# A change to a kernel

A Trainium2 kernel in raw Bass. Each change is traced through the code before it is run; then its result is given, and at the end why.

## The inputs

From the reference program:

~~~python
kernel_name = 'mk_adaln_d2_jaxref_r8_444a40'
~~~

The reference program's inputs, by name, type and shape:

~~~text
L0_attn_x: float32 [4, 1024, 128]
L0_attn_Wq: float32 [128, 128]
L0_attn_bq: float32 [128]
L0_attn_Wk: float32 [128, 128]
L0_attn_bk: float32 [128]
L0_attn_Wv: float32 [128, 128]
L0_attn_bv: float32 [128]
L0_attn_Wo: float32 [128, 128]
L0_attn_bo: float32 [128]
L0_attn_m: float32 [16]
L0_ffn_gate_weight: float32 [8, 128]
L0_ffn_gate_up_proj: float32 [8, 256, 128]
L0_ffn_down_proj: float32 [8, 128, 128]
L0_ffn_similarity_matrix: float32 [8, 8]
L0_c: float32 [4, 128]
L0_wmod: float32 [128, 768]
L1_attn_mask: int32 [2, 256]
L1_attn_q_w: float32 [128, 128]
L1_attn_q_b: float32 [128]
L1_attn_k_w: float32 [128, 128]
L1_attn_k_b: float32 [128]
L1_attn_v_w: float32 [128, 128]
L1_attn_v_b: float32 [128]
L1_attn_out_w: float32 [128, 128]
L1_attn_out_b: float32 [128]
L1_ffn_Wg: float32 [128, 8]
L1_ffn_W1: float32 [8, 128, 512]
L1_ffn_b1: float32 [8, 512]
L1_ffn_W2: float32 [8, 512, 128]
L1_ffn_b2: float32 [8, 128]
L1_c: float32 [4, 128]
L1_wmod: float32 [128, 768]
~~~

## The kernel

This version passes the check below. Parts that the changes do not touch are left out, as marked.

~~~python
import math
from contextlib import ExitStack
import concourse.bass as bass
from concourse import mybir
ALU = mybir.AluOpType
ACT = mybir.ActivationFunctionType
# ... lines 7 to 12 stand in the diff
H, DH = 16, 8
E = 8
F1 = 512
FC = F1 // P
N = B * S
T = N // P
GT = 4
GN = GT * P
G = T // GT
BG = S // GN
# ... lines 23 to 31 left out
KT = S // P
# ... lines 33 to 36 left out
ds = bass.ds
class Chain:
    def __init__(self, eng, sem, base=0):
        self.eng, self.sem, self.base, self.n = eng, sem, base, 0
    def add(self, ins):
        ins.then_inc(self.sem, 1)
        self.n += 1
    def wait(self):
        self.eng.wait_ge(self.sem, self.base + self.n)
    def link(self, ins):
        self.add(ins)
        self.wait()
def wait_pos(eng, sem, value):
    if not (isinstance(value, int) and value <= 0):
        eng.wait_ge(sem, value)
class Kernel:
    def __init__(self, nc, ctx, ins, out):
        self.nc, self.ctx, self.ins, self.out = nc, ctx, ins, out
        self.X = self.sb("X", [P, T, D])
        self.HT = self.sb("HT", [P, N])
        self.MV = self.sb("MV", [P, T, 2])
        self.bstats = self.sb("bstats", [P, GT, 6])
# ... lines 59 to 63 left out
        self.mv4 = self.sb("mv4", [P, GT, 2])
        self.kvmask = self.sb("kvmask", [P, P])
        self.mark = self.sb("mark", [P, 1])
        self.gated = self.sb("gated", [P, 2, GT, D])
        self.ident = self.sb("ident", [P, P])
        self.identb = self.sb("identb", [P, P], BF16)
# ... lines 70 to 75 stand in the diff
    def sb(self, name, shape, dt=F32):
        return self.ctx.enter_context(self.nc.sbuf_tensor(name, shape, dt))
    def sem(self, name):
# ... lines 79 to 94 stand in the diff
        nc = self.nc
        nc.vector.tensor_scalar(self.std[:], self.MV[:, :, 1], LN_EPS, None, ALU.add).then_inc(s_var, 1)
        dve.wait_ge(s_std, 1)
        chain.link(nc.vector.reciprocal(self.rstd[:], self.std[:]))
        chain.link(nc.vector.scalar_tensor_tensor(out=self.nmr[:], in0=self.MV[:, :, 0], scalar=-1.0, in1=self.rstd[:],
                                                  op0=ALU.mult, op1=ALU.mult))
# ... lines 101 to 113 left out
    def modulate(self, dst, src, layer, which, b):
        return self.nc.scalar.activation(dst, src, ACT.Identity, scale=self.modv[:, layer, 2 * which + 1, ds(b, 1)],
                                         bias=self.modv[:, layer, 2 * which, ds(b, 1)])
    def gate(self, y, layer, which, b, slot=0):
        g = self.gate_row[:, layer, ds(b, 1), which, :].broadcast_to([P, GT, D])
        return self.nc.vector.tensor_tensor(self.gated[:, slot], y, g, ALU.mult)
    def add_gated(self, tile0, slot=0, eng=None):
        x = self.X[:, ds(tile0, GT), :]
        return (eng or self.nc.vector).tensor_tensor(x, x, self.gated[:, slot], ALU.add)
def psum(nc, stack, name, n, cols=512):
    return [stack.enter_context(nc.psum_tensor(f"{name}{i}", [P, cols], F32)) for i in range(n)]
def row_of(ap, n):
    return bass.AP(ap.tensor, 0, [[0, P], [1, n]])
def phase_setup(k, bufs):
    nc, ins = k.nc, k.ins
    s_load, s_chain, s_silu, s_spread, s_sig, s_mod, s_zero = k.sems("set", "load chain silu spread sig mod zero")
    Q, K, Vs, zero_rows = bufs
    with ExitStack() as ph:
        def tmp(name, shape):
            return ph.enter_context(nc.sbuf_tensor(name, shape, F32))
# ... lines 134 to 139 left out
        loads = [(cT[:, 0, :], ins["L0_cT"]), (cT[:, 1, :], ins["L1_cT"]),
                 (wmod[0][:], ins["L0_wmod"]), (wmod[1][:], ins["L1_wmod"]),
                 (k.ident[:], consts[:, 0:P]), (headmask[:], consts[:, P:2 * P]), (k.rank[:], consts[:, 2 * P:2 * P + E]),
                 (k.eye8[:], consts[:, 2 * P + E:2 * P + E + E * E].rearrange("p (i j) -> p i j", i=E)),
                 (m_col[:], bass.AP(ins["L0_attn_m"].tensor, 0, [[1, H], [0, DH], [1, 1]]))]
        xv = ins["L0_attn_x"].rearrange("b (t p) d -> p (b t) d", p=P)
        loads += [(k.X[:, g * GT:(g + 1) * GT, :], xv[:, g * GT:(g + 1) * GT, :]) for g in range(G)]
        with nc.Block() as block:
            @block.sync
            def _(sp):
                for dst, src in loads:
                    sp.dma_start(dst, src).then_inc(s_load, 16)
            @block.gpsimd
            def _(pool):
                chain = Chain(pool, s_zero)
                chain.link(nc.gpsimd.memset(K[:].bitcast(U32), 0))
                chain.link(nc.gpsimd.memset(Q[:].bitcast(U32), 0))
                chain.link(nc.gpsimd.memset(zero_rows[:].bitcast(U32), 0))
                chain.link(nc.gpsimd.memset(Vs[:], 1.0))
                for par in range(2):
                    chain.link(nc.gpsimd.memset(K[64 * par + 32:64 * par + 64, :, :, par, :], -1.0))
            @block.scalar
            def _(act):
                act.wait_ge(s_load, 16 * len(loads))
                nc.scalar.activation(m_sig[:, 0:1], m_col[:], ACT.Sigmoid).then_inc(s_sig, 1)
                nc.scalar.activation(cs[:], cT[:], ACT.Silu).then_inc(s_silu, 1)
                act.wait_ge(s_sig, 1)
                nc.scalar.activation(m_sig[:, 1:2], m_sig[:, 0:1], ACT.Exp, scale=-math.log(S)).then_inc(s_sig, 1)
            @block.tensor
            def _(pe):
                pe.wait_ge(s_silu, 1)
                for layer in range(2):
                    for i, j in enumerate((0, 1, 3, 4)):
                        at = (layer * 4 + i) * B
                        nc.tensor.matmul(p_col[:, at:at + B], wmod[layer][:, j * D:(j + 1) * D], cs[:, layer, :], start=True, stop=True)
                pe.wait_ge(s_spread, 1)
                for layer in range(2):
                    for b in range(B):
                        for i, j in enumerate((2, 5)):
                            at = (b % 2) * 2 * D + i * D
# ... lines 180 to 183 left out
            def _(dve):
                chain = Chain(dve, s_chain)
# ... lines 186 to 191 stand in the diff
                    chain.wait()
                    k.stats(chain, g * GT)
                dve.wait_ge(s_sig, 2)
                chain.add(nc.vector.tensor_scalar(k.kvmask[:], headmask[:], m_sig[:, 1:2], None, ALU.mult))
# ... lines 196 to 207 left out
def phase_linear_attention(k):
    nc, ins = k.nc, k.ins
    s_w, s_var, s_std, s_chain, s_xn, s_xT, s_hT, s_qkv, s_biased, s_sq, s_sum, s_root, s_unit = k.sems(
        "la", "w var std chain xn xT hT qkv biased sq sum root unit")
    s_kv, s_kvT, s_g, s_gm, s_qT, s_qTs, s_o, s_gated, s_x = k.sems("la2", "kv kvT g gm qT qTs o gated x")
    RING = 3
    with ExitStack() as ph:
        def tmp(name, shape):
            return ph.enter_context(nc.sbuf_tensor(name, shape, F32))
# ... lines 217 to 223 left out
        loads = [(w_qkv[:, i * D:(i + 1) * D], ins[f"L0_attn_W{n}"]) for i, n in enumerate("qkv")]
        loads += [(b_qkv[:, i * D:(i + 1) * D], row_of(ins[f"L0_attn_b{n}"], D)) for i, n in enumerate("qkv")]
        loads += [(w_o[:], ins["L0_attn_Wo"]), (b_o[:], ins["L0_attn_bo"].unsqueeze(0))]
        with nc.Block() as block:
            @block.sync
            def _(sp):
                for dst, src in loads:
                    sp.dma_start(dst, src).then_inc(s_w, 16)
# ... lines 232 to 268 left out
                def turn(g):
                    pe.wait_ge(s_xn, g + 1)
                    wait_pos(pe, s_hT, g)
                    k.transpose_group(p_x, g % 2).then_inc(s_xT, 1)
                def project(g):
                    pe.wait_ge(s_hT, g + 1)
                    for t in range(GT):
                        n = g * GT + t
                        wait_pos(pe, s_biased, n - 2)
                        nc.tensor.matmul(p_qkv[n % 3][:, 0:3 * D], k.hT[:, g % 2, t * P:(t + 1) * P], w_qkv[:],
                                         start=True, stop=True).then_inc(s_qkv, 1)
# ... lines 280 to 318 left out
            def _(pool):
                for g in range(G):
                    pool.wait_ge(s_gated, g + 1)
                    k.add_gated(g * GT, g % 2, nc.gpsimd).then_inc(s_x, 1)
            @block.vector
            def _(dve):
# ... lines 325 to 327 left out
                for i in range(G + 4):
# ... lines 329 to 347 left out
                    if 1 <= i <= G:
# ... lines 349 to 353 left out
                        nc.vector.tensor_tensor(qk, qk, iv, ALU.mult).then_inc(s_unit, 1)
                    if 3 <= i < G + 3:
                        g = i - 3
                        dve.wait_ge(s_o, g + 1)
                        wait_pos(dve, s_x, g - 1)
                        k.gate(p_o[:, :].rearrange("p (t d) -> p t d", t=GT), 0, 0, g // BG, g % 2).then_inc(s_gated, 1)
                    if i >= 4:
                        dve.wait_ge(s_x, i - 3)
                        k.stats(chain, (i - 4) * GT)
                        chain.wait()
def top_two(k, dve, chain, act_sems, scr, guard):
    nc = k.nc
    s_shift, s_exp = act_sems
    p, first, second, cand, v1, v2, r = (scr[n] for n in ("p", "first", "second", "cand", "v1", "v2", "r"))
# ... lines 368 to 371 left out
    nc.vector.tensor_tensor(p[:], p[:], wide(v1), ALU.subtract).then_inc(s_shift, 1)
# ... lines 373 to 385 left out
    chain.link(nc.vector.tensor_scalar(r[:], r[:], guard[1], None, guard[0]))
    chain.link(nc.vector.reciprocal(r[:], r[:]))
    chain.link(nc.vector.tensor_tensor(v1[:], v1[:], r[:], ALU.mult))
    chain.link(nc.vector.tensor_tensor(v2[:], v2[:], r[:], ALU.mult))
# ... lines 390 to 400 stand in the diff
        w_gate = tmp("w_gate", [P, E])
        scr = {n: tmp(n, [P, T, E]) for n in ("p", "first", "second", "cand")}
        scr |= {n: tmp(n, [P, T]) for n in ("v1", "v2", "r")}
# ... lines 404 to 409 stand in the diff
            used, prim, best, move = tmp("used", [P, E]), tmp("prim", [P, E]), tmp("best", [P, E]), tmp("move", [P, E])
            eq, far = tmp("eq", [P, E, E]), tmp("far", [P, E])
            route, routeT = tmp("route", [P, E, E]), tmp("routeT", [P, E, E])
            spread = tmp("spread", [P, T, E, E])
            mine.append((sim[:], bass.AP(ins["L0_ffn_similarity_matrix"].tensor, 0, [[0, P], [E, E], [1, E]])))
        with nc.Block() as block:
            @block.sync
            def _(sp):
                for dst, src in mine:
                    sp.dma_start(dst, src).then_inc(s_w, 16)
                for dst, src, s in loads:
                    sp.dma_start(dst, src).then_inc(s, 16)
            @block.scalar
            def _(act):
                k.norm_act(act, s_var, s_std)
# ... lines 425 to 432 stand in the diff
                def logits(g):
                    pe.wait_ge(s_hT, g + 1)
# ... lines 435 to 442 left out
                        logits(g - 1)
                logits(G - 1)
# ... lines 445 to 450 stand in the diff
                k.norm_dve(dve, chain, s_var, s_std)
                for g in range(G):
                    wait_pos(dve, s_xT, g - 1)
                    for t in range(GT):
                        last = k.normalise(g * GT + t, t, g % 2)
                    last.then_inc(s_xn, 1)
# ... lines 457 to 463 stand in the diff
                dve.wait_ge(s_prim, 2)
                chain.link(nc.vector.tensor_scalar(prim[:], p_c[:, 0:E], 0.5, None, ALU.is_gt))
                chain.link(nc.vector.tensor_scalar(far[:], prim[:], -1.0, NEG, ALU.add, ALU.mult))
                dve.wait_ge(s_w, 16 * len(mine))
# ... lines 468 to 480 left out
                chain.link(nc.vector.tensor_tensor(route[:], route[:], move[:].unsqueeze(2).broadcast_to([P, E, E]), ALU.mult))
                chain.link(nc.vector.tensor_tensor(route[:], route[:], k.eye8[:], ALU.add))
                chain.link(nc.vector.tensor_copy(routeT[:], route[:].rearrange("p i j -> p j i")))
# ... lines 484 to 563 stand in the diff
        "qkv", "w var std chain xn xT hT proj full rest v vs split")
    s_store = k.sems("qkv_store", "0 1")
    with ExitStack() as ph:
        def tmp(name, shape, dt=F32):
            return ph.enter_context(nc.sbuf_tensor(name, shape, dt))
        w = {n: tmp(f"w_{n}", [P, D]) for n in "qkv"}
        bias = tmp("bias_qk", [P, 2])
# ... lines 571 to 575 left out
        loads = [(w[n][:], ins[f"L1_attn_{n}_wT"]) for n in "qkv"]
# ... lines 577 to 582 left out
        with nc.Block() as block:
            @block.sync
            def _(sp):
                for dst, src in loads:
                    sp.dma_start(dst, src).then_inc(s_w, 16)
                for b in range(B):
                    for i, (dram, order) in enumerate(((q_dram, Q_PARTS), (k_dram, K_PARTS))):
                        sp.wait_ge(s_split, 2 * ((b + 1) * BG - 1) + i + 1)
                        for t, n in enumerate(order):
                            sp.dma_start(dram[t][:, b * S:(b + 1) * S], part[:, b % 2, i, n, :]).then_inc(s_store[b % 2], 16)
                for slot in range(2):
                    sp.wait_ge(s_store[slot], stores * B // 2)
            @block.scalar
            def _(act):
# ... lines 597 to 625 left out
                def turn(g):
                    pe.wait_ge(s_xn, g + 1)
                    wait_pos(pe, s_hT, g - 1)
                    k.transpose_group(p_x[g % 2], g % 2).then_inc(s_xT, 1)
# ... lines 630 to 671 left out
def phase_attention(k, V, C, q_dram, k_dram, bufs):
    nc = k.nc
    s_top, s_max, s_mparts, s_mT, s_mrows, s_mdma, s_qk, s_exp, s_v, s_pv, s_o, s_oT, s_c, s_chain, s_recip = k.sems(
        "at", "top max mparts mT mrows mdma qk exp v pv o oT c chain recip")
    s_slot = k.sems("at_slot", "0 1 2 3")
    Q, K, Vs, zero_rows = bufs
    with ExitStack() as ph:
        def tmp(name, shape, dt=F32):
            return ph.enter_context(nc.sbuf_tensor(name, shape, dt))
# ... lines 681 to 688 left out
        p_t = psum(nc, ph, "p_t", 1)[0]
# ... lines 690 to 692 left out
        with nc.Block() as block:
# ... lines 694 to 733 left out
                def step(base, c, last):
                    j = base * CYCLE + c
                    if c % 2 == 0 and (not last or c + 2 < CYCLE):
                        wait_pos(pool, s_pv, KT * j)
                        values(base, c + 2)
# ... lines 739 to 842 left out
            def _(dve):
# ... lines 844 to 848 left out
                def parts(base, c):
# ... lines 850 to 860 left out
                    nc.vector.tensor_tensor(view[:, :, :, :, 2], heads(rest), view[:, :, :, :, 1], ALU.subtract).then_inc(s_mparts, 1)
                def normalise(base, c):
# ... lines 863 to 867 left out
                    tile0 = base_batch(base, c) * KT + (c % 2) * GT
                    at = quad(c) * 4 * DH
                    dst = C[:, ds(tile0, GT), at:at + 4 * DH].rearrange("p t (h d) -> p t h d", h=4)
                    nc.vector.tensor_tensor(dst, o[:, :, :, 0:DH],
                                            recip[:].rearrange("p (t h) -> p t h", t=GT).unsqueeze(3).broadcast_to([P, GT, 4, DH]),
                                            ALU.mult).then_inc(s_c, 1)
                def step(base, c, last):
# ... lines 875 to 882 left out
                for c in range(2):
                    for n in range(TOPS):
                        tops(0, c, n)
                    if c == 0:
# ... lines 887 to 893 stand in the diff
        def tmp(name, shape):
            return ph.enter_context(nc.sbuf_tensor(name, shape, F32))
        w_o, b_o = tmp("w_o1", [P, D]), tmp("b_o1", [1, D])
        p_c, p_o = psum(nc, ph, "p_c", 2), psum(nc, ph, "p_o1", 2)
        with nc.Block() as block:
            @block.sync
# ... lines 900 to 905 stand in the diff
                    act.wait_ge(s_cT, g + 1)
                    wait_pos(act, s_o, g - 1)
                    nc.scalar.activation(k.hT[:, g % 2, :], p_c[g % 2][:, :], ACT.Copy).then_inc(s_cTs, 1)
            @block.tensor
            def _(pe):
                def turn(g):
                    wait_pos(pe, s_cTs, g - 1)
                    for t in range(GT):
                        last = nc.tensor.transpose(p_c[g % 2][:, t * P:(t + 1) * P], C[:, g * GT + t, :], k.ident[:])
                    last.then_inc(s_cT, 1)
                def project(g):
                    pe.wait_ge(s_cTs, g + 1)
                    wait_pos(pe, s_gated, g - 1)
# ... lines 919 to 923 left out
                pe.wait_ge(s_w, 32)
# ... lines 925 to 930 left out
            def _(dve):
                chain = Chain(dve, s_chain)
                for g in range(G):
                    dve.wait_ge(s_o, g + 1)
                    k.gate(p_o[g % 2][:, :].rearrange("p (t d) -> p t d", t=GT), 1, 0, g // BG).then_inc(s_gated, 1)
                    dve.wait_ge(s_gated, g + 1)
# ... lines 937 to 951 stand in the diff
                with sp.Fori(0, G) as g:
                    sp.wait_ge(s_res, g + 1)
                    sp.dma_start(out_v[:, ds(g * GT, GT), :], k.X[:, ds(g * GT, GT), :]).then_inc(s_out, 16)
# ... lines 955 to 1035 stand in the diff
            bufs = (tensor(attn, "Q", [P, QUADS, 2, S], BF16),
                    tensor(attn, "K", [P, QUADS, 2, 2, S], BF16),
                    tensor(attn, "Vs", [P, 2, KT, 4, 32]),
                    tensor(attn, "zero_rows", [3, 2, S], BF16))
            V = tensor(attn, "V", [P, T, D])
# ... lines 1041 to 1061 stand in the diff
    from concourse.bass_utils import run_bass_kernel_spmd
    a = {n: np.asarray(v) for n, v in inputs.items()}
# ... lines 1064 to 1084 left out
~~~

## The check

Each version is built for the chip and then run in the instruction-level simulator with its race detector on. The run must end, and the outputs must be finite and agree with the reference within bounds. A version can fail by a data race, a semaphore race, a deadlock, NaN or inf, wrong values, a read of memory that it has not written, or a refusal by the build. The simulator fills memory that was never written with NaN and refuses most reads of bytes that still belong to an earlier tile.

## Change 1, to the kernel above

~~~diff
--- before.py
+++ after.py
@@ -7,6 +7,7 @@
 AX_X = mybir.AxisListType.X
 F32 = mybir.dt.float32
 BF16 = mybir.dt.bfloat16
+F32R = mybir.dt.float32r
 U32 = mybir.dt.uint32
 P = 128
 B, S, D = 4, 1024, 128
@@ -70,6 +71,8 @@
         self.ones = self.sb("ones", [P, P])
         self.rank = self.sb("rank", [P, E])
         self.eye8 = self.sb("eye8", [P, E, E])
+        self.pick = self.sb("pick", [2 * E, E, P], F32R)
+        self.WT = self.sb("WT", [2 * E, N], F32R)
         self.modv = self.sb("modv", [P, 2, 4, B])
         self.gate_row = self.sb("gate_row", [P, 2, B, 2, D])
         self.wts = self.sb("wts", [P, T, E])
@@ -79,16 +82,19 @@
         return self.ctx.enter_context(self.nc.semaphore(name))
     def sems(self, tag, names):
         return [self.sem(f"{tag}_{n}") for n in names.split()]
-    def stats(self, chain, tile0, x=None):
+    def stats(self, chain, tile0, loop=False):
         nc = self.nc
-        for t in range(GT):
-            chain.add(nc.vector.bn_stats(self.bstats[:, t, :], self.X[:, tile0 + t, :] if x is None else x[:, t, :]))
-        chain.wait()
-        if x is not None:
+        if loop:
             nc.vector.memset(self.mark[:], 0.0)
         for t in range(GT):
-            chain.add(nc.vector.bn_aggr(self.MV[:, tile0 + t, :] if x is None else self.mv4[:, t, :], self.bstats[:, t, :]))
-        if x is not None:
+            chain.add(nc.vector.bn_stats(self.bstats[:, t, :], self.X[:, tile0 + t, :] if not loop else
+                                         self.X[:, ds(tile0 + t, 1), :].rearrange("p o d -> p (o d)")))
+        chain.wait()
+        if loop:
+            nc.vector.memset(self.mark[:], 0.0)
+        for t in range(GT):
+            chain.add(nc.vector.bn_aggr(self.mv4[:, t, :] if loop else self.MV[:, tile0 + t, :], self.bstats[:, t, :]))
+        if loop:
             chain.wait()
             chain.link(nc.vector.tensor_scalar(self.MV[:, ds(tile0, GT), :], self.mv4[:], 1.0, None, ALU.mult))
     def norm_dve(self, dve, chain, s_var, s_std):
@@ -186,6 +192,8 @@
                 chain.add(nc.vector.memset(k.ones[:], 1.0))
                 dve.wait_ge(s_load, 16 * len(loads))
                 chain.add(nc.vector.tensor_copy(k.identb[:], k.ident[:]))
+                ones_at = [k.ident[0:2 * E, i * E:(i + 1) * E].unsqueeze(2).broadcast_to([2 * E, E, P]) for i in range(2)]
+                chain.add(nc.vector.tensor_tensor(k.pick[:], ones_at[0], ones_at[1], ALU.add))
                 dve.wait_ge(s_silu, 1)
                 nc.vector.tensor_copy(cspread[:], cs[:].rearrange("p l b -> p (l b)").unsqueeze(2).broadcast_to([P, 2 * B, P])).then_inc(s_spread, 1)
                 for g in range(G):
@@ -390,11 +398,12 @@
     chain.link(nc.vector.tensor_tensor(cand[:], first[:], wide(v1), ALU.mult))
     chain.link(nc.vector.tensor_tensor(k.wts[:], second[:], wide(v2), ALU.mult))
     chain.link(nc.vector.tensor_tensor(k.wts[:], k.wts[:], cand[:], ALU.add))
-def phase_gating(k, layer, w_name, guard, loads):
+def phase_gating(k, layer, w_name, guard, loads, splits):
     nc, ins = k.nc, k.ins
     tag = f"g{layer}"
     s_w, s_var, s_std, s_chain, s_xn, s_xT, s_hT, s_logit, s_shift, s_exp, s_prim = k.sems(
         tag, "w var std chain xn xT hT logit shift exp prim")
+    s_high, s_low, s_parts, s_wT, s_wTs = k.sems(tag + "b", "high low parts wT wTs")
     with ExitStack() as ph:
         def tmp(name, shape):
             return ph.enter_context(nc.sbuf_tensor(f"{tag}_{name}", shape, F32))
@@ -404,6 +413,8 @@
         p_x = psum(nc, ph, f"{tag}_px", 2)
         p_l = psum(nc, ph, f"{tag}_pl", 1)[0]
         p_c = psum(nc, ph, f"{tag}_pc", 1)[0]
+        p_w = psum(nc, ph, f"{tag}_pw", 2)
+        parts = tmp("parts", [P, T, 2 * E])
         mine = [(w_gate[:], ins[w_name])]
         if layer == 0:
             sim = tmp("sim", [P, E, E])
@@ -425,8 +436,19 @@
                 for g in range(G):
                     act.wait_ge(s_xT, g + 1)
                     k.modulate(k.HT[:, g * GN:(g + 1) * GN], p_x[g % 2][:, :], layer, 1, g // BG).then_inc(s_hT, 1)
+                    for whole, high, _, s, value in splits[g * len(splits) // G:(g + 1) * len(splits) // G]:
+                        act.wait_ge(s, value)
+                        nc.scalar.activation(high, whole, ACT.Copy).then_inc(s_high, 1)
                 act.wait_ge(s_shift, 1)
                 nc.scalar.activation(scr["p"][:], scr["p"][:], ACT.Exp).then_inc(s_exp, 1)
+                for g in range(G):
+                    act.wait_ge(s_wT, g + 1)
+                    nc.scalar.activation(k.WT[:, g * GN:(g + 1) * GN], p_w[g % 2][0:2 * E, :], ACT.Copy).then_inc(s_wTs, 1)
+            @block.gpsimd
+            def _(pool):
+                for i, (whole, high, low, _, _) in enumerate(splits):
+                    pool.wait_ge(s_high, i + 1)
+                    nc.gpsimd.tensor_tensor(low, whole, high, ALU.subtract).then_inc(s_low, 1)
             @block.tensor
             def _(pe):
                 pe.wait_ge(s_w, 16 * len(mine))
@@ -445,6 +467,12 @@
                 if layer == 0:
                     pe.wait_ge(s_prim, 1)
                     nc.tensor.matmul(p_c[:, 0:E], k.ones[:], used[:], start=True, stop=True).then_inc(s_prim, 1)
+                pe.wait_ge(s_parts, 2)
+                for g in range(G):
+                    wait_pos(pe, s_wTs, g - 1)
+                    for t in range(GT):
+                        last = nc.tensor.transpose(p_w[g % 2][0:2 * E, t * P:(t + 1) * P], parts[:, g * GT + t, :], k.ident[:])
+                    last.then_inc(s_wT, 1)
             @block.vector
             def _(dve):
                 chain = Chain(dve, s_chain)
@@ -457,7 +485,13 @@
                 dve.wait_ge(s_logit, G)
                 chain.link(nc.vector.tensor_copy(scr["p"][:], p_l[:, 0:T * E].rearrange("p (t e) -> p t e", e=E)))
                 top_two(k, dve, chain, (s_shift, s_exp), scr, guard)
+                def split_weights():
+                    high = parts[:, :, 0:E].bitcast(F32R)
+                    nc.vector.tensor_copy(high, k.wts[:]).then_inc(s_parts, 1)
+                    dve.wait_ge(s_parts, 1)
+                    nc.vector.tensor_tensor(parts[:, :, E:2 * E], k.wts[:], high, ALU.subtract).then_inc(s_parts, 1)
                 if layer:
+                    split_weights()
                     return
                 chain.wait()
                 nc.vector.tensor_reduce(used[:], scr["first"][:].rearrange("p t e -> p e t"), AX_X, ALU.max).then_inc(s_prim, 1)
@@ -484,80 +518,148 @@
                 chain.link(nc.vector.tensor_tensor(spread[:], k.wts[:].unsqueeze(2).broadcast_to([P, T, E, E]),
                                                    routeT[:].unsqueeze(1).broadcast_to([P, T, E, E]), ALU.mult))
                 chain.link(nc.vector.tensor_reduce(k.wts[:], spread[:], AX_X, ALU.add))
-def phase_experts0(k, w_gu, w_down, s_weights):
+                split_weights()
+def by_groups(eng, step):
+    step(0, 0, False)
+    with eng.Fori(0, B - 1) as base:
+        for c in range(1, BG + 1):
+            step(base, c, False)
+    step(B - 1, 1, True)
+def product3(nc, out, lhs, rhs, start=True, stop=True):
+    (lh, ll), (rh, rl) = lhs, rhs
+    nc.tensor.matmul(out, lh, rh, start=start, stop=False)
+    nc.tensor.matmul(out, lh, rl, start=False, stop=False)
+    return nc.tensor.matmul(out, ll, rh, start=False, stop=stop)
+def split_input(k, dve, s_x, x, w_rows, g):
+    h = k.HT[:, ds(g * GN, GN)]
+    k.nc.vector.tensor_scalar(x[:, 0, :], h, 1.0, None, ALU.mult).then_inc(s_x, 1)
+    dve.wait_ge(s_x, 2 * g + 1)
+    k.nc.vector.tensor_tensor(x[:, 1, :], h, x[:, 0, :], ALU.subtract)
+    k.nc.vector.tensor_scalar(w_rows, k.WT[:, ds(g * GN, GN)], 1.0, None, ALU.mult).then_inc(s_x, 1)
+def phase_experts0(k, w_gu, w_down):
     nc = k.nc
-    s_chain, s_gu, s_silu, s_mid, s_y, s_acc = k.sems("x0", "chain gu silu mid y acc")
+    s_chain, s_x, s_gu, s_silu, s_t, s_mid, s_high, s_low, s_y, s_yT, s_turn, s_gated, s_res = k.sems(
+        "x0", "chain x gu silu t mid high low y yT turn gated res")
     with ExitStack() as ph:
-        def tmp(name, shape):
-            return ph.enter_context(nc.sbuf_tensor(name, shape, F32))
-        gate_s, mid, acc = tmp("gate_s", [P, 2, GN]), tmp("mid", [P, 2, GN]), tmp("acc0", [P, GT, D])
-        p_g, p_u, p_y = psum(nc, ph, "p_g", 2), psum(nc, ph, "p_u", 2), psum(nc, ph, "p_y", 2)
+        def tmp(name, shape, dt=F32):
+            return ph.enter_context(nc.sbuf_tensor(name, shape, dt))
+        x = tmp("x0_parts", [P, 2, 2, GN], F32R)
+        w_rows = tmp("w0_rows", [2 * E, 2, GN], F32R)
+        gate_s, mid = tmp("gate_s", [P, 2, GN]), tmp("mid", [P, 2, GN])
+        mid_parts = tmp("mid_parts", [P, 2, 2, GN], F32R)
+        yT = tmp("yT0", [P, GN])
+        p_g, p_u, p_w = psum(nc, ph, "p_g", 2), psum(nc, ph, "p_u", 2), psum(nc, ph, "p_w0", 2)
+        p_y, p_t = psum(nc, ph, "p_y0", 1)[0], psum(nc, ph, "p_t0", 1)[0]
+        stat_steps = 2 * GT + 1
+        def first(g):
+            return isinstance(g, int) and g == 0
         with nc.Block() as block:
             @block.scalar
             def _(act):
-                with act.Fori(0, B) as b:
-                    for j in range(BG):
-                        for e in range(E):
-                            n = (b * BG + j) * E + e
-                            act.wait_ge(s_gu, n + 1)
-                            nc.scalar.activation(gate_s[:, e % 2, :], p_g[e % 2][:, :], ACT.Silu).then_inc(s_silu, 1)
+                def high(n, slot):
+                    act.wait_ge(s_mid, n + 1)
+                    nc.scalar.activation(mid_parts[:, slot, 0, :], mid[:, slot, :], ACT.Copy).then_inc(s_high, 1)
+                def out_of_psum(g):
+                    act.wait_ge(s_y, g + 1)
+                    nc.scalar.activation(yT[:], p_y[:, :], ACT.Copy).then_inc(s_yT, 1)
+                def step(base, c, last):
+                    g = base * BG + c
+                    for e in range(E):
+                        n = g * E + e
+                        act.wait_ge(s_gu, n + 1)
+                        wait_pos(act, s_mid, n - 1)
+                        nc.scalar.activation(gate_s[:, e % 2, :], p_g[e % 2][:, :], ACT.Silu).then_inc(s_silu, 1)
+                        if e or not first(g):
+                            high(n - 1, (e + 1) % 2)
+                        if e == 1 and not first(g):
+                            out_of_psum(g - 1)
+                by_groups(act, step)
+                high(G * E - 1, 1)
+                out_of_psum(G - 1)
             @block.tensor
             def _(pe):
-                def project(g, e):
-                    rhs = k.HT[:, ds(g * GN, GN)]
-                    nc.tensor.matmul(p_g[e % 2][:, :], w_gu[:, e, 0:P], rhs, start=True, stop=True)
-                    nc.tensor.matmul(p_u[e % 2][:, :], w_gu[:, e, P:2 * P], rhs, start=True, stop=True).then_inc(s_gu, 1)
+                def project(g, c, e):
+                    n = g * E + e
+                    wait_pos(pe, s_silu, n - 1)
+                    wait_pos(pe, s_mid, n - 1)
+                    if e == 0:
+                        pe.wait_ge(s_x, 2 * g + 2)
+                    xs = (x[:, c % 2, 0, :], x[:, c % 2, 1, :])
+                    nc.tensor.matmul(p_w[e % 2][:, :], k.pick[:, e, :], w_rows[:, c % 2, :], start=True, stop=True)
+                    for p, at in ((p_g, 0), (p_u, P)):
+                        ws = (w_gu[0][:, e, at:at + P], w_gu[1][:, e, at:at + P])
+                        last = product3(nc, p[e % 2][:, :], ws, xs)
+                    last.then_inc(s_gu, 1)
                 def down(g, e):
                     n = g * E + e
-                    pe.wait_ge(s_mid, n + 1)
-                    pe.wait_ge(s_acc, n + 1)
-                    for t in range(GT):
-                        last = nc.tensor.matmul(p_y[e % 2][:, t * D:(t + 1) * D], mid[:, e % 2, t * P:(t + 1) * P], w_down[:, e, :],
-                                                start=True, stop=True)
-                    last.then_inc(s_y, 1)
-                pe.wait_ge(s_weights, 32)
-                with pe.Fori(0, B) as b:
-                    for j in range(BG):
-                        g = b * BG + j
-                        project(g, 0)
-                        for e in range(1, E):
-                            project(g, e)
-                            down(g, e - 1)
-                        down(g, E - 1)
+                    pe.wait_ge(s_low, n + 1)
+                    if e == 0:
+                        wait_pos(pe, s_yT, g)
+                    ws = (w_down[0][:, e, :], w_down[1][:, e, :])
+                    last = product3(nc, p_y[:, :], ws, (mid_parts[:, e % 2, 0, :], mid_parts[:, e % 2, 1, :]), e == 0, e == E - 1)
+                    if e == E - 1:
+                        last.then_inc(s_y, 1)
+                def turn(g):
+                    pe.wait_ge(s_yT, g + 1)
+                    for t in range(GT):
+                        last = nc.tensor.transpose(p_t[:, t * P:(t + 1) * P], yT[:, t * P:(t + 1) * P], k.ident[:])
+                    last.then_inc(s_turn, 1)
+                def step(base, c, last):
+                    g = base * BG + c
+                    for e in range(E):
+                        project(g, c, e)
+                        if e >= 2:
+                            down(g, e - 2)
+                        elif not first(g):
+                            down(g - 1, E - 2 + e)
+                        if e == 3 and not first(g):
+                            turn(g - 1)
+                by_groups(pe, step)
+                down(G - 1, E - 2)
+                down(G - 1, E - 1)
+                turn(G - 1)
+            @block.gpsimd
+            def _(pool):
+                with pool.Fori(0, G) as g:
+                    pool.wait_ge(s_gated, g + 1)
+                    k.add_gated(g * GT, 0, nc.gpsimd).then_inc(s_res, 1)
             @block.vector
             def _(dve):
-                def middle(g, e):
-                    dve.wait_ge(s_silu, g * E + e + 1)
-                    nc.vector.tensor_tensor(mid[:, e % 2, :], gate_s[:, e % 2, :], p_u[e % 2][:, :], ALU.mult).then_inc(s_mid, 1)
-                def accumulate(g, e):
-                    n = g * E + e
-                    dve.wait_ge(s_y, n + 1)
-                    dve.wait_ge(s_acc, n + 2)
-                    for t in range(GT):
-                        w, y = k.wts[:, ds(g * GT + t, 1), e], p_y[e % 2][:, t * D:(t + 1) * D]
-                        if e == 0:
-                            last = nc.vector.tensor_scalar(acc[:, t, :], y, w, None, ALU.mult)
-                        else:
-                            last = nc.vector.scalar_tensor_tensor(out=acc[:, t, :], in0=y, scalar=w, in1=acc[:, t, :],
-                                                                  op0=ALU.mult, op1=ALU.add)
-                    last.then_inc(s_acc, 1)
-                nc.vector.memset(k.gated[:, 0, 0, 0:1], 0.0).then_inc(s_acc, 2)
-                steps = BG * (4 + 2 * GT)
-                with dve.Fori(0, B) as b:
-                    chain = Chain(dve, s_chain, b * steps)
-                    for j in range(BG):
-                        g = b * BG + j
-                        middle(g, 0)
-                        for e in range(1, E):
-                            middle(g, e)
-                            accumulate(g, e - 1)
-                        accumulate(g, E - 1)
-                        dve.wait_ge(s_acc, (g + 1) * E + 2)
-                        chain.link(k.gate(acc[:], 0, 1, b))
-                        chain.link(k.add_gated(g * GT))
-                        chain.link(nc.vector.tensor_scalar(acc[:], k.X[:, ds(g * GT, GT), :], 1.0, None, ALU.mult))
-                        k.stats(chain, g * GT, acc)
-                    assert chain.n == steps, chain.n
+                def low(n, slot):
+                    dve.wait_ge(s_high, n + 1)
+                    nc.vector.tensor_tensor(mid_parts[:, slot, 1, :], mid[:, slot, :], mid_parts[:, slot, 0, :],
+                                            ALU.subtract).then_inc(s_low, 1)
+                def gate(g, b):
+                    dve.wait_ge(s_turn, g + 1)
+                    k.gate(p_t[:, :].rearrange("p (t d) -> p t d", t=GT), 0, 1, b).then_inc(s_gated, 1)
+                def stats(g):
+                    chain = Chain(dve, s_chain, g * stat_steps)
+                    dve.wait_ge(s_res, g + 1)
+                    k.stats(chain, g * GT, True)
+                    assert chain.n == stat_steps
+                def step(base, c, last):
+                    g = base * BG + c
+                    for e in range(E):
+                        n = g * E + e
+                        dve.wait_ge(s_silu, n + 1)
+                        nc.vector.tensor_tensor(gate_s[:, e % 2, :], gate_s[:, e % 2, :], p_w[e % 2][:, :], ALU.mult).then_inc(s_t, 1)
+                        if e or not first(g):
+                            low(n - 1, (e + 1) % 2)
+                        dve.wait_ge(s_t, n + 1)
+                        nc.vector.tensor_tensor(mid[:, e % 2, :], gate_s[:, e % 2, :], p_u[e % 2][:, :], ALU.mult).then_inc(s_mid, 1)
+                        if not first(g):
+                            if e == 4:
+                                gate(g - 1, base + (c - 1) // BG)
+                            if e == 6:
+                                stats(g - 1)
+                        if e == 5 and not last:
+                            split_input(k, dve, s_x, x[:, (c + 1) % 2], w_rows[:, (c + 1) % 2, :], g + 1)
+                split_input(k, dve, s_x, x[:, 0], w_rows[:, 0, :], 0)
+                by_groups(dve, step)
+                low(G * E - 1, 1)
+                gate(G - 1, B - 1)
+                stats(G - 1)
+                dve.wait_ge(s_chain, G * stat_steps)
 def phase_qkv(k, V, q_dram, k_dram):
     nc, ins = k.nc, k.ins
     s_w, s_var, s_std, s_chain, s_xn, s_xT, s_hT, s_proj, s_full, s_rest, s_v, s_vs, s_split = k.sems(
@@ -887,7 +989,7 @@
                         parts(0, 0)
                 run(dve, step)
                 normalise(B - 1, CYCLE - 1)
-def phase_project(k, C):
+def phase_project(k, C, loads):
     nc, ins = k.nc, k.ins
     s_w, s_chain, s_cT, s_cTs, s_o, s_gated = k.sems("pr", "w chain cT cTs o gated")
     with ExitStack() as ph:
@@ -900,6 +1002,8 @@
             def _(sp):
                 sp.dma_start(w_o[:], ins["L1_attn_out_wT"]).then_inc(s_w, 16)
                 sp.dma_start(b_o[:], ins["L1_attn_out_b"].unsqueeze(0)).then_inc(s_w, 16)
+                for dst, src, s in loads:
+                    sp.dma_start(dst, src).then_inc(s, 16)
             @block.scalar
             def _(act):
                 for g in range(G):
@@ -937,15 +1041,23 @@
                     chain.link(k.add_gated(g * GT))
                     k.stats(chain, g * GT)
                     chain.wait()
-def phase_experts1(k, w1, b1, w2, b2, s_weights):
+def phase_experts1(k, w1, b1, w2, b2):
     nc = k.nc
-    s_chain, s_up, s_gelu, s_y, s_acc, s_res, s_out = k.sems("x1", "chain up gelu y acc res out")
+    s_x, s_w, s_ws, s_up, s_gelu, s_low, s_y, s_mul, s_b, s_acc, s_turn, s_gated, s_res, s_out = k.sems(
+        "x1", "x w ws up gelu low y mul b acc turn gated res out")
     out_v = k.out.rearrange("b (t p) d -> p (b t) d", p=P)
     with ExitStack() as ph:
-        def tmp(name, shape):
-            return ph.enter_context(nc.sbuf_tensor(name, shape, F32))
-        hid, acc = tmp("hid", [P, 2, FC, GN]), tmp("acc1", [P, GT, D])
+        def tmp(name, shape, dt=F32):
+            return ph.enter_context(nc.sbuf_tensor(name, shape, dt))
+        x = tmp("x1_parts", [P, 2, 2, GN], F32R)
+        w_rows = tmp("w1_rows", [2 * E, 2, GN], F32R)
+        hid = tmp("hid", [P, FC, GN])
+        hid_parts = tmp("hid_parts", [P, 2, 2, FC, GN], F32R)
+        w_rep, weighted, acc = tmp("w_rep", [P, 2, GN]), tmp("weighted", [P, 2, GN]), tmp("acc1", [P, 2, GN])
         p_h, p_y = psum(nc, ph, "p_h", 4), psum(nc, ph, "p_y1", 2)
+        p_w, p_t = psum(nc, ph, "p_w1", 1)[0], psum(nc, ph, "p_t1", 1)[0]
+        def first(g):
+            return isinstance(g, int) and g == 0
         with nc.Block() as block:
             @block.sync
             def _(sp):
@@ -955,81 +1067,117 @@
                 sp.wait_ge(s_out, 16 * G)
             @block.scalar
             def _(act):
-                with act.Fori(0, B) as b:
-                    for j in range(BG):
-                        for e in range(E):
-                            n = (b * BG + j) * E + e
-                            act.wait_ge(s_y, n + 1)
-                            for c in range(FC):
-                                act.wait_ge(s_up, n * FC + c + 1)
-                                nc.scalar.activation(hid[:, e % 2, c, :], p_h[c][:, :], ACT.Gelu, bias=b1[:, e, c:c + 1]).then_inc(s_gelu, 1)
+                def step(base, c, last):
+                    for e in range(E):
+                        n = (base * BG + c) * E + e
+                        act.wait_ge(s_w, n + 1)
+                        wait_pos(act, s_mul, n - 1)
+                        nc.scalar.activation(w_rep[:, e % 2, :], p_w[:, :], ACT.Copy).then_inc(s_ws, 1)
+                        wait_pos(act, s_y, n - 1)
+                        for f in range(FC):
+                            act.wait_ge(s_up, n * FC + f + 1)
+                            wait_pos(act, s_low, (n - 1) * FC + f + 1)
+                            nc.scalar.activation(hid[:, f, :], p_h[f][:, :], ACT.Gelu, bias=b1[:, e, f:f + 1])
+                            nc.scalar.activation(hid_parts[:, e % 2, 0, f, :], p_h[f][:, :], ACT.Gelu, bias=b1[:, e, f:f + 1]).then_inc(s_gelu, 1)
+                by_groups(act, step)
             @block.tensor
             def _(pe):
-                def up(g, e):
+                def weight_row(g, c, e):
+                    wait_pos(pe, s_ws, g * E + e)
+                    nc.tensor.matmul(p_w[:, :], k.pick[:, e, :], w_rows[:, c % 2, :], start=True, stop=True).then_inc(s_w, 1)
+                def up(g, c, e):
                     n = g * E + e
-                    rhs = k.HT[:, ds(g * GN, GN)]
-                    for c in range(FC):
-                        pe.wait_ge(s_gelu, n * FC + c + 1)
-                        nc.tensor.matmul(p_h[c][:, :], w1[:, e, c * P:(c + 1) * P], rhs, start=True, stop=True).then_inc(s_up, 1)
-                def down(g, e):
-                    n = g * E + e
-                    pe.wait_ge(s_gelu, (n + 2) * FC)
-                    pe.wait_ge(s_acc, n + 1)
-                    for t in range(GT):
-                        for c in range(FC):
-                            last = nc.tensor.matmul(p_y[e % 2][:, t * D:(t + 1) * D], hid[:, e % 2, c, t * P:(t + 1) * P], w2[:, e, c, :],
-                                                    start=(c == 0), stop=(c == FC - 1))
+                    xs = (x[:, c % 2, 0, :], x[:, c % 2, 1, :])
+                    for f in range(FC):
+                        wait_pos(pe, s_gelu, (n - 1) * FC + f + 1)
+                        cols = slice(f * P, (f + 1) * P)
+                        product3(nc, p_h[f][:, :], (w1[0][:, e, cols], w1[1][:, e, cols]), xs).then_inc(s_up, 1)
+                def second_biases(c):
+                    nc.tensor.matmul(p_t[:, :], b2[0][:], w_rows[:, c % 2, :], start=True, stop=False)
+                    nc.tensor.matmul(p_t[:, :], b2[1][0:E, :], w_rows[0:E, c % 2, :], start=False, stop=True).then_inc(s_b, 1)
+                def down(n, e):
+                    pe.wait_ge(s_low, (n + 1) * FC)
+                    wait_pos(pe, s_mul, n - 1)
+                    for f in range(FC):
+                        hs = (hid_parts[:, e % 2, 0, f, :], hid_parts[:, e % 2, 1, f, :])
+                        last = product3(nc, p_y[e % 2][:, :], (w2[0][:, e, f, :], w2[1][:, e, f, :]), hs, f == 0, f == FC - 1)
                     last.then_inc(s_y, 1)
-                pe.wait_ge(s_weights, 64)
-                with pe.Fori(0, B) as b:
-                    for j in range(BG):
-                        g = b * BG + j
-                        up(g, 0)
-                        for e in range(1, E):
-                            up(g, e)
-                            down(g, e - 1)
-                        down(g, E - 1)
+                def turn(g, slot):
+                    pe.wait_ge(s_acc, (g + 1) * E)
+                    for t in range(GT):
+                        last = nc.tensor.transpose(p_t[:, t * P:(t + 1) * P], acc[:, slot, t * P:(t + 1) * P], k.ident[:])
+                    last.then_inc(s_turn, 1)
+                def step(base, c, last):
+                    g = base * BG + c
+                    pe.wait_ge(s_x, 2 * g + 2)
+                    for e in range(E):
+                        weight_row(g, c, e)
+                        up(g, c, e)
+                        if e == 0:
+                            second_biases(c)
+                        if e or not first(g):
+                            down(g * E + e - 1, (e - 1) % E)
+                        if e == 3 and not first(g):
+                            pe.wait_ge(s_acc, g * E + 1)
+                            turn(g - 1, (c + 1) % 2)
+                by_groups(pe, step)
+                down(G * E - 1, E - 1)
+                turn(G - 1, (G - 1) % 2)
             @block.vector
             def _(dve):
-                nc.vector.memset(k.gated[:, 0, 0, 0:1], 0.0).then_inc(s_acc, 2)
-                nc.vector.memset(k.gated[:, 0, 0, 1:2], 0.0).then_inc(s_y, 2)
-                nc.vector.memset(k.gated[:, 0, 0, 2:3], 0.0).then_inc(s_gelu, FC)
-                dve.wait_ge(s_weights, 64)
-                steps = BG * (E + 1)
-                with dve.Fori(0, B) as b:
-                    chain = Chain(dve, s_chain, b * steps)
-                    for j in range(BG):
-                        g = b * BG + j
-                        for e in range(E):
-                            for t in range(GT):
-                                w = k.wts[:, ds(g * GT + t, 1), e]
-                                if e == 0:
-                                    last = nc.vector.tensor_scalar(acc[:, t, :], b2[:, e, :], w, None, ALU.mult)
-                                else:
-                                    last = nc.vector.scalar_tensor_tensor(out=acc[:, t, :], in0=b2[:, e, :], scalar=w, in1=acc[:, t, :],
-                                                                          op0=ALU.mult, op1=ALU.add)
-                            chain.link(last)
-                        for e in range(E):
-                            n = g * E + e
-                            dve.wait_ge(s_y, n + 3)
-                            if e:
-                                dve.wait_ge(s_acc, n + 2)
-                            for t in range(GT):
-                                last = nc.vector.scalar_tensor_tensor(out=acc[:, t, :], in0=p_y[e % 2][:, t * D:(t + 1) * D],
-                                                                      scalar=k.wts[:, ds(g * GT + t, 1), e], in1=acc[:, t, :],
-                                                                      op0=ALU.mult, op1=ALU.add)
-                            last.then_inc(s_acc, 1)
-                        dve.wait_ge(s_acc, (g + 1) * E + 2)
-                        chain.link(k.gate(acc[:], 1, 1, b))
-                        k.add_gated(g * GT).then_inc(s_res, 1)
-                        dve.wait_ge(s_res, g + 1)
-                    assert chain.n == steps, chain.n
+                def low(n, e, f):
+                    dve.wait_ge(s_gelu, n * FC + f + 1)
+                    nc.vector.tensor_tensor(hid_parts[:, e % 2, 1, f, :], hid[:, f, :], hid_parts[:, e % 2, 0, f, :],
+                                            ALU.subtract).then_inc(s_low, 1)
+                def weigh(n, slot):
+                    dve.wait_ge(s_ws, n + 1)
+                    dve.wait_ge(s_y, n + 1)
+                    wait_pos(dve, s_acc, n - 1)
+                    nc.vector.tensor_tensor(weighted[:, slot, :], p_y[slot][:, :], w_rep[:, slot, :], ALU.mult).then_inc(s_mul, 1)
+                def accumulate(g, e, acc_slot):
+                    n = g * E + e
+                    dve.wait_ge(s_mul, n + 1)
+                    if e == 0:
+                        dve.wait_ge(s_b, g + 1)
+                    else:
+                        dve.wait_ge(s_acc, n)
+                    a = acc[:, acc_slot, :]
+                    nc.vector.tensor_tensor(a, weighted[:, e % 2, :], p_t[:, :] if e == 0 else a, ALU.add).then_inc(s_acc, 1)
+                def finish(g, b):
+                    dve.wait_ge(s_turn, g + 1)
+                    k.gate(p_t[:, :].rearrange("p (t d) -> p t d", t=GT), 1, 1, b).then_inc(s_gated, 1)
+                    dve.wait_ge(s_gated, g + 1)
+                    k.add_gated(g * GT).then_inc(s_res, 1)
+                    dve.wait_ge(s_res, g + 1)
+                def step(base, c, last):
+                    g = base * BG + c
+                    for e in range(E):
+                        n = g * E + e
+                        low(n, e, 0)
+                        if e >= 2:
+                            accumulate(g, e - 2, c % 2)
+                        elif not first(g):
+                            accumulate(g - 1, E - 2 + e, (c + 1) % 2)
+                        for f in range(1, FC):
+                            low(n, e, f)
+                        if e or not first(g):
+                            weigh(n - 1, (e + 1) % 2)
+                        if e == 4 and not first(g):
+                            finish(g - 1, base + (c - 1) // BG)
+                        if e == 5 and not last:
+                            split_input(k, dve, s_x, x[:, (c + 1) % 2], w_rows[:, (c + 1) % 2, :], g + 1)
+                split_input(k, dve, s_x, x[:, 0], w_rows[:, 0, :], 0)
+                by_groups(dve, step)
+                accumulate(G - 1, E - 2, (G - 1) % 2)
+                weigh(G * E - 1, 1)
+                accumulate(G - 1, E - 1, (G - 1) % 2)
+                finish(G - 1, B - 1)
 def build(nc, ins, out):
     with ExitStack() as ctx:
         k = Kernel(nc, ctx, ins, out)
         q_dram = nc.dram_tensor("q_parts", [TERMS, P, N], BF16).ap()
         k_dram = nc.dram_tensor("k_parts", [TERMS, P, N], BF16).ap()
-        s_w0, s_w1 = k.sem("weights0"), k.sem("weights1")
+        s_w0, s_w1 = k.sem("weights0"), k.sems("weights1", "up down")
         def tensor(stack, name, shape, dt=F32):
             return stack.enter_context(nc.sbuf_tensor(name, shape, dt))
         with ExitStack() as attn:
@@ -1041,21 +1189,34 @@
             phase_setup(k, bufs)
             phase_linear_attention(k)
             with ExitStack() as mixture:
-                w_gu, w_down = tensor(mixture, "w_gu", [P, E, 2 * P]), tensor(mixture, "w_down", [P, E, D])
-                phase_gating(k, 0, "L0_ffn_gate_wT", (ALU.max, 1e-12),
-                             [(w_gu[:], ins["L0_ffn_gu"], s_w0), (w_down[:], ins["L0_ffn_down"], s_w0)])
-                phase_experts0(k, w_gu, w_down, s_w0)
+                w_gu = [tensor(mixture, f"w_gu_{n}", [P, E, 2 * P], F32R) for n in ("high", "low")]
+                w_down = [tensor(mixture, f"w_down_{n}", [P, E, D], F32R) for n in ("high", "low")]
+                with ExitStack() as whole:
+                    gu, down = tensor(whole, "w_gu", [P, E, 2 * P]), tensor(whole, "w_down", [P, E, D])
+                    pieces = [tuple(w[:, e:e + E // 2, :] for w in (gu, *w_gu)) + (s_w0, 32) for e in (0, E // 2)]
+                    pieces += [(down[:], w_down[0][:], w_down[1][:], s_w0, 32)]
+                    phase_gating(k, 0, "L0_ffn_gate_wT", (ALU.max, 1e-12),
+                                 [(gu[:], ins["L0_ffn_gu"], s_w0), (down[:], ins["L0_ffn_down"], s_w0)], pieces)
+                phase_experts0(k, w_gu, w_down)
             phase_qkv(k, V, q_dram, k_dram)
             C = k.HT[:].rearrange("p (t d) -> p t d", d=D)
             phase_attention(k, V, C, q_dram, k_dram, bufs)
-        w1, b1 = k.sb("w1", [P, E, F1]), k.sb("b1", [P, E, FC])
-        w2, b2 = k.sb("w2", [P, E, FC, D]), k.sb("b2", [P, E, D])
-        phase_project(k, C)
-        phase_gating(k, 1, "L1_ffn_Wg", (ALU.add, 1e-9), [
-            (w1[:], ins["L1_ffn_W1"].rearrange("e d f -> d e f"), s_w1), (b1[:], ins["L1_ffn_b1"], s_w1),
-            (w2[:], ins["L1_ffn_W2"].rearrange("e (c f) d -> f e c d", f=P), s_w1),
-            (b2[:], bass.AP(ins["L1_ffn_b2"].tensor, 0, [[0, P], [D, E], [1, D]]), s_w1)])
-        phase_experts1(k, w1, b1, w2, b2, s_w1)
+        w1 = [k.sb(f"w1_{n}", [P, E, F1], F32R) for n in ("high", "low")]
+        w2 = [k.sb(f"w2_{n}", [P, E, FC, D], F32R) for n in ("high", "low")]
+        b2 = [k.sb(f"b2_{n}", [2 * E, D], F32R) for n in ("high", "low")]
+        b1 = k.sb("b1", [P, E, FC])
+        with ExitStack() as whole:
+            up, down, bias = tensor(whole, "w1", [P, E, F1]), tensor(whole, "w2", [P, E, FC, D]), tensor(whole, "b2", [2 * E, D])
+            b2_src = ins["L1_ffn_b2"]
+            loads = [(up[:], ins["L1_ffn_W1"].rearrange("e d f -> d e f"), s_w1[0]), (b1[:], ins["L1_ffn_b1"], s_w1[0]),
+                     (down[:], ins["L1_ffn_W2"].rearrange("e (c f) d -> f e c d", f=P), s_w1[1]),
+                     (bias[0:E, :], b2_src, s_w1[1]), (bias[E:2 * E, :], b2_src, s_w1[1])]
+            pieces = [tuple(w[:, e:e + 2, :] for w in (up, *w1)) + (s_w1[0], 32) for e in range(0, E, 2)]
+            pieces += [tuple(w[:, e:e + 2] for w in (down, *w2)) + (s_w1[1], 48) for e in range(0, E, 2)]
+            pieces += [(bias[:], b2[0][:], b2[1][:], s_w1[1], 48)]
+            phase_project(k, C, loads)
+            phase_gating(k, 1, "L1_ffn_Wg", (ALU.add, 1e-9), [], pieces)
+        phase_experts1(k, w1, b1, w2, b2)
 def kernel(**inputs):
     import numpy as np
     import concourse.bacc as bacc
~~~

### Trace

1. The diff, in order:
 - F32R alias. New persistent `pick` [16,8,128] and `WT` [16,4096].
 - `stats` gains a `loop` form that uses `mark` and `mv4`.
 - Setup writes `pick` on the Vector engine.
 - Gating gains `splits`, `parts`, `p_w` (two banks) and five semaphores. ScalarE writes high parts, GpSimd low parts; PE and ScalarE build `WT`.
 - New helpers are `by_groups`, `product3` and `split_input`.
 - Experts0 is rewritten: slots of `x`, `w_rows`, `gate_s`, `mid`, `mid_parts`; one `yT`; eight banks.
 - Project issues the layer 1 loads.
 - Experts1 is rewritten: `hid`, `hid_parts`, `w_rep`, `weighted`, `acc`; eight banks.
 - `build` adds high/low weights and `whole` stacks.

2. Does it fit? Three [P,T] statistics, `xn` and `hT` are taken for the five omitted lines.
 - Persistent: X 16384, HT 16384, WT 16384, gate_row 8192, gated 4096, pick 4096, xn 4096, hT 4096, wts 1024, small tensors 2980. Sum 77732.
 - Attention, with QUADS = 4: 16384 + 32768 + 8192 + 4096 + 16384 = 77824.
 - Split weights of layer 0: 24576. Sum 180132.
 - Experts0: 8192 + 4096 + 4096 + 4096 + 8192 + 2048 = 30720, giving 210852.
 - Gating 0: 12288 + 15936 on 180132, giving 208356.
 - Experts1: 77732 + 66688 + 65536 = 209956.
 The Trainium skill's SBUF page puts about 208 KiB in use after the descriptor scratch. All three are below it, by about 2,000 bytes at the tightest.

3. PSUM: gating 2+1+1+2 = 6 visible banks; experts0 2+2+2+1+1 = 8; experts1 4+2+1+1 = 8. Each output is at most 512 fp32. Named semaphores number about 131, below the 256 on the core, of which some are reserved.

4. `pick[i,e,:] = ident[i,e] + ident[i,8+e]` is one where i mod 8 = e, so a product with `w_rows` adds high and low weights. It follows `dve.wait_ge(s_load, 16 * len(loads))`, so `ident` is there.

5. Are all splits issued? Layer 0 has 3: `g*3//8` steps up after g = 2, 5 and 7. Layer 1 has 9: one per group and two at g = 7. The waits match: `s_w0` 32 from two loads, `s_w1[0]` 32 from up and b1, `s_w1[1]` 48 from three loads. GpSimd follows `s_high`, and it touches SBUF only. Final `WT` and low writes are met across the Block's end, whose internals are not printed; nothing is rested on that.

6. Transposes: `parts[:, tile, :]` is [128,16] and its output `p_w[...][0:2 * E, ...]` is [16,128]. `wait_pos(pe, s_wTs, g - 1)` frees the two slots. `pe.wait_ge(s_parts, 2)` covers both halves.

7. `by_groups` with BG = 2, G = 8 visits g = 0, then 1 to 6, then 7, and c has the parity of g. The loop form of `stats` adds 4 + 4 + 1 = 9, which is `stat_steps`.

8. Experts0, `x`: group g+1 is split at e == 5 of group g into the slot of g-1. By then the Vector engine has passed `s_silu` n+1, ScalarE has passed `s_gu` n+1, and the TensorE page says matmuls complete in program order. Group g-1's projections are done. PE waits `s_x` 2g+2, which the third instruction raises. Closed.

9. Experts0, banks and `gate_s`: `project` of n waits `s_silu` and `s_mid` at n-1, so n-2 has been read out of the slot. Silu n waits `s_mid` n-1. `p_y` waits `wait_pos(pe, s_yT, g)` at e = 0. `p_t` is rewritten only after `gate`, through later `s_mid` waits. Closed.

10. Experts0, `mid_parts`: who frees a slot before `high` and `low` overwrite it? `high(n - 1, (e + 1) % 2)` has only `act.wait_ge(s_mid, n + 1)` on its own index. The reader of the earlier contents is `down` of index n-3. In a step, ScalarE has first passed `act.wait_ge(s_gu, n + 1)`, raised by `project` n. PE order is project(n-1), down(n-3), project(n), so that wait implies down(n-3) is complete. At n = 2, nothing earlier uses the slot. At n = 63, high(62) writes slot 0; down(60) preceded project(63). Closed inside the loop.

11. The tail: after `by_groups(act, step)` comes `high(G * E - 1, 1)`, which is index 63, slot 1. The earlier reader of slot 1 is down(61), e = 5. PE at g = 7, e = 7 runs `project(g, c, e)` for 63 and only then `down(g, e - 2)`, which is down(61). There is no project(64). ScalarE's latest knowledge of PE is `s_gu` = 64, raised by project(63), before down(61).

12. Does another chain cover it? high(63) waits `s_mid` 64. mid(63) on the Vector engine followed `s_silu` 64, `s_high` 63 (for low(62)) and `s_t` 64. Those lead to project(63) and no further. `s_turn` 7, met at e == 4, comes from turn(6), issued at e = 3. `s_res` comes from GpSimd after that gate. `s_y` is raised only by e = 7 of a group; its eighth increment is waited for by `out_of_psum(G - 1)`, after high(63). Nothing orders down(61)'s reads of `mid_parts[:, 1, 0, :]` before ScalarE's write.

13. The same holds for `low(G * E - 1, 1)`: it waits `s_high` 64 and writes `mid_parts[:, 1, 1, :]`, which down(61) reads as its low part. Two buffers serve a pipeline whose consumer runs two experts behind, and only the following projection supplied the release.

14. Would time hide it? down(61) needs `s_low` 62, reached at step 62, so PE probably starts it straight after project(63), while Silu and two Vector instructions precede high(63). Values probably come out right, but that is timing, not an order.

15. Experts1: ScalarE waits `wait_pos(act, s_y, n - 1)` before writing `hid_parts` of n, so down(n-2) is explicitly done, and the last low is inside the loop. `hid` is freed by `s_low`, `p_h` by `s_gelu`, `w_rep` by `s_mul`. `p_t` holds biases until `pe.wait_ge(s_acc, g * E + 1)`, then the transposes; `finish` at e == 4 reads them, before lows on which the next group's up depends. Closed.

16. Deadlock in experts1: turn(g-1) at e = 3 needs accumulate(g,0), at Vector e = 2, which needs weigh(g,0) at e = 1 and down(g,0) at PE e = 1. All are earlier in their queues. The bias product uses `b2[0]` over 16 rows and `b2[1]` over 8, giving b·w to split accuracy.

17. Forecast: the only fault found is the tail of experts0, where the last high and low parts overwrite slot 1 with no order against down(61). It is present on every schedule as a missing order, though the accesses may not overlap in time. Tight space and the reliance on the Block's end are lesser doubts. The race detector is expected to report `mid_parts`.

Verdict before the run: it fails with a data race (chance of passing: 27 in 100).

### Result

The version failed with a data race.

~~~text
RaceCondition: Single-core race (core 0)
WRITE(mid_parts) without proper synchronization with prior op READ(mid_parts) which is PE instruction #979, but this WRITE is only synchronized with PE instructions through #976.
Prior Instruction I-2069 :  PE Matmult out=[dt.float32@p_y00_set:[[512, 128], [1, 512]]] in=[dt.float32r@mid_parts_set+1024:[[2048, 128], [1, 512]], dt.float32r@w_down_low_set+640:[[1024, 128], [1, 128]]] start_tensor_calc=False stop_tensor_calc=False tile_size=(128, 128) tile_position=(0, 0) 
Current Instruction I-1576 : ACT Activation wait:S[x0_mid]>=64 out=[dt.float32r@mid_parts_set+1024:[[2048, 128], [1, 512]]] in=[dt.float32@mid_set+512:[[1024, 128], [1, 512]], 0, 1, 0] func=ActivationFunctionType.Copy  update:S[x0_high]++1
~~~

## Trying a fix

Steps 10 to 13 found this. PE #979 is the third product of `down` 61: `w_down_low` at 640 is e = 5, and `mid_parts` at 1024 is slot 1, high part. ScalarE's `high(G * E - 1, 1)` knows PE only through #976, the end of `project` 63. `down` 61 needs a completion signal.

~~~diff
--- before.py
+++ after.py
@@ -539,6 +539,6 @@
 def phase_experts0(k, w_gu, w_down):
     nc = k.nc
-    s_chain, s_x, s_gu, s_silu, s_t, s_mid, s_high, s_low, s_y, s_yT, s_turn, s_gated, s_res = k.sems(
-        "x0", "chain x gu silu t mid high low y yT turn gated res")
+    s_chain, s_x, s_gu, s_silu, s_t, s_mid, s_high, s_low, s_y, s_yT, s_turn, s_gated, s_res, s_free = k.sems(
+        "x0", "chain x gu silu t mid high low y yT turn gated res free")
     with ExitStack() as ph:
         def tmp(name, shape, dt=F32):
@@ -575,4 +575,5 @@
                             out_of_psum(g - 1)
                 by_groups(act, step)
+                act.wait_ge(s_free, G)
                 high(G * E - 1, 1)
                 out_of_psum(G - 1)
@@ -600,4 +601,6 @@
                     if e == E - 1:
                         last.then_inc(s_y, 1)
+                    elif e == E - 3:
+                        last.then_inc(s_free, 1)
                 def turn(g):
                     pe.wait_ge(s_yT, g + 1)
~~~

`down` at e = 5 runs once per group, so `s_free` reaches 8 exactly when `down` 61 completes, and the tail waits for that. `low` 63 follows through `s_high`. No deadlock arises: `down` 61 needs only `s_low` 62, raised inside the loop. One more semaphore, about 132 by the trace's count, still fits. The other slot reuses in both expert phases recount as ordered. A hidden fault in later phases is the main doubt. Chance of passing: 85 in 100.

The patched version passed the check.

The pass confirms that a completion signal from `down` at e = 5 supplies the missing order; the patched version was not run on a chip. It cures the fault: `s_free` reaches 8 only with down(61), and the last `low` follows through `s_high`. The cost is one semaphore, one wait and eight increments, of which the first seven only count. The tail write gives up a possible overlap with down(61), which was never safe. No other printed place needs mending.

## Why change 1 failed

A write into a reused slot needs a wait that orders it after the slot's previous reader when that reader is on another engine; the code and the message show the case. Before the change every `down` raised `s_y`, and `accumulate` waited for it before `middle` refilled that slot of `mid`. The change signals `s_y` once per group.

A chip has no such order either; whether the accesses would overlap there was not run. Silu 63 and Vector work come before the write and may hide the fault.

The trace in hindsight. The forecast was right. Steps 11 and 12 decided it.

One count in step 14 is false: "Silu and two Vector instructions precede high(63)". Three Vector instructions follow Silu 63: the product with `p_w`, low(62) and mid(63).

Step 13's second overwrite, `low(G * E - 1, 1)`, is real in the failing code. The patched version orders it through `s_high` 64, which now comes after the wait on `s_free`.

Step 2 rested on left-out lines for five tensors, and steps 3 and 5 noted unseen banks and the Block's end. The patched version, with the same buffers, closes the space and Block doubts for this check.

To carry over. When a double-buffered loop's slot is released only by the next iteration's earlier work on the consuming engine, check the epilogue after the last trip: name the wait that orders its write after the slot's last reader.
